# A change to a kernel

A Trainium2 kernel in raw Bass. Each change is traced through the code before it is run; then its result is given, and at the end why.

## The inputs

From the reference program:

~~~python
kernel_name = 'mk_macaron_d1_jaxref_r4_0ed17a'
~~~

The reference program's inputs, by name, type and shape:

~~~text
L0_attn_x: float32 [4, 1024, 512]
L0_attn_W_in: float32 [2048, 512]
L0_attn_conv_w: float32 [1024, 4]
L0_attn_conv_b: float32 [1024]
L0_attn_Wx: float32 [160, 1024]
L0_attn_dt_ln_w: float32 [128]
L0_attn_b_ln_w: float32 [16]
L0_attn_c_ln_w: float32 [16]
L0_attn_Wdt: float32 [1024, 128]
L0_attn_dt_bias: float32 [1024]
L0_attn_A: float32 [1024, 16]
L0_attn_D: float32 [1024]
L0_attn_Wout: float32 [512, 1024]
L0_ffn_gate_w: float32 [1408, 512]
L0_ffn_up_w: float32 [1408, 512]
L0_ffn_down_w: float32 [512, 1408]
L0_ffn_gate_s: float32 [1408]
L0_ffn_up_s: float32 [1408]
L0_ffn_down_s: float32 [512]
~~~

## The kernel

This version passes the check below. Parts that the changes do not touch are left out, as marked.

~~~python
from contextlib import ExitStack
import numpy as np
import concourse.bass as bass
from concourse import mybir
P = 128
TC = 512
NCH = 8
H = 512
NI = 8
N = 16
J = 11
R = 128
HALO = 3
SLOTS = 3
DWELL = 12.0
LAG = 3
CUT = 4
ROUND = ("ffn1", "prep_in", "post", "prep_dt", "ffn2")
NT = 2
RANK = {"z": {}, "l": dict(pe=0, act=0, dve=0, pool=0), "c": dict(act=1, dve=1, pool=1),
        "m": dict(pe=1, act=1, dve=1, pool=1), "d": dict(act=2, dve=2, pool=2),
        "t": dict(pe=0, dve=3, act=3), "s": dict(act=4, dve=4, pool=4)}
GU, DN, WIN, WO = 0, 2 * J, 3 * J, 3 * J + 16
NPIECE = 3 * J + 16 + 8
EPS = 1e-5
F32 = mybir.dt.float32
F32R = mybir.dt.float32r
ALU = mybir.AluOpType
ACT = mybir.ActivationFunctionType
C_GS, C_US, C_DS, C_CW, C_CB, C_DTB, C_D, C_A = 0, 11, 22, 26, 58, 66, 74, 82
C_TLN = 210
NCONST = 211
class Counter:
    def __init__(self, handle):
        self.handle = handle
        self.n = 0
    def up(self, by):
        self.n += by
        return (self, self.n)
def span(eng, n, block):
    if eng == "pe":
        return 0.107 if block else max(n, 64) / 2400.0
    if eng == "act":
        return 0.22 + n / 1200.0
    if eng == "dve":
        return 0.12 + n / 960.0
    return 0.12 + n / 460.0
class Thread:
    def __init__(self, rank, streams, counter, name, engines):
        self.rank = rank
        self.streams = streams
        self.c = {e: counter(f"{name}_{e}") for e in engines}
    def put(self, eng, key, waits, fn, sem, time, table=None):
        waits = [w for w in waits if w is not None]
        self.streams.setdefault((eng, key), (self.rank, []))[1].append((waits, fn, sem, time, table))
    def op(self, eng, fn, *waits, n=TC, table=None):
        done = self.c[eng].up(1)
        self.put(eng, id(self), waits, fn, (self.c[eng], 1), span(eng, n, False), table)
        return done
    def matmul(self, fn, *waits, n=TC, block=False, last=False):
        done = self.c["pe"].up(1) if last else None
        self.put("pe", id(self), waits, fn, (self.c["pe"], 1) if last else None, span("pe", n, block))
        return done
    def dma(self, counter, out, in_, *waits):
        done = counter.up(16)
        size = 4
        for d in out.shape:
            size *= d
        self.put("sp", id(counter), waits, lambda e: e.dma_start(out, in_), (counter, 16), size / 370e3)
        return done
def merge(streams, start):
# ... lines 72 to 74 left out
    table = [None]
    switched = [0.0]
    dma = [0.0]
# ... lines 78 to 84 left out
    while left:
        best = None
        for eng, those in by_engine.items():
            free = clock.get(eng, 0.0)
            for rank, k in those:
                items = streams[k][1]
                h = heads[k]
                if h == len(items):
                    continue
                waits, _, _, _, tab = items[h]
                at = free
                for c, v in waits:
                    if v <= start.get(c, 0):
                        continue
# ... lines 99 to 102 left out
                else:
# ... lines 104 to 107 left out
                    if best is None or cost < best[0]:
                        best = (cost, at, eng, k)
        assert best is not None, "the streams wait for each other"
        _, at, eng, k = best
        waits, fn, sem, time, tab = streams[k][1][heads[k]]
        heads[k] += 1
        left -= 1
        order.setdefault(eng, []).append((waits, fn, sem, at))
        if eng == "sp":
            clock[eng] = at + 0.06
# ... lines 118 to 134 left out
def play(eng, items, passed):
    for waits, fn, sem, _ in items:
        for counter, value in waits:
            if passed.get(counter, 0) < value:
                passed[counter] = value
                eng.wait_ge(counter.handle, value)
        ins = fn(eng)
        if sem is not None:
            ins.then_inc(sem[0].handle, sem[1])
def macaron(nc, x_in, wp_in, wx_in, wdt_in, const_in, lnw_in, ds_in, ident_in, out):
    ctx = ExitStack()
    with ctx:
        def sb(name, shape, dt=F32):
            return ctx.enter_context(nc.sbuf_tensor(name, shape, dt))
        counters = []
        def counter(name):
            counters.append(Counter(ctx.enter_context(nc.semaphore(name))))
            return counters[-1]
        def dram(name, shape, dt=F32):
            return nc.dram_tensor(name, shape, dt).ap()
        wsp = dram("wsp", [NPIECE, P, 2, 512])
        xn_d = [dram(f"xn{s}_d", [NCH * TC, H]) for s in range(3)]
        x2_d = dram("x2_d", [NCH * TC, H])
        x3_d = dram("x3_d", [NCH * TC, H])
        u_d = dram("u_d", [NCH, NI, P, TC])
        sg_d = dram("sg_d", [NCH, NI, P, TC])
        xd_d = dram("xd_d", [NCH, NI, P, TC])
        dl_d = dram("dl_d", [NCH, NI, P, TC])
        du_d = dram("du_d", [NCH, NI, P, TC])
        b_d = dram("b_d", [NCH, N, TC])
        y_d = dram("y_d", [NCH * TC, NI * P])
        wring = sb("wring", [P, SLOTS, 2, 512], F32R)
        wxs = sb("wxs", [P, 2, NI, R + 2 * N], F32R)
        wdts = sb("wdts", [P, 2, NI * P], F32R)
        xnb = sb("xnb", [P, 4, H])
        xT = sb("xT", [P, 2, 4, TC], F32R)
        act = sb("act", [P, 2, J, TC], F32R)
        th = sb("th", [P, 2, TC])
        aa = sb("aa", [P, 3, TC])
        hd = sb("hd", [P, 3, TC])
        tb = sb("tb", [P, 8, TC])
        hb = sb("hb", [P, 2, TC + 4])
        ssb = sb("ssb", [P, 4, R + 2 * N])
        ssq = sb("ssq", [P, 4, 3])
        rr = sb("rr", [P, 4, 3])
        bn = sb("bn", [P, 4, 32])
        bT = sb("bT", [P, P])
        st = sb("st", [P, 4, 6])
        mv = sb("mv", [P, 4, 2])
        ve = sb("ve", [P, 4])
        rs = sb("rs", [P, 4])
        mhalf = sb("mhalf", [P, 12])
        hsave = sb("hsave", [P, NI, 4])
        cst = sb("cst", [P, NCONST])
        csh = sb("csh", [P, 11 + 11 + 4 + 40])
        lnw = sb("lnw", [P, 2 * N])
        ident = sb("ident", [P, P])
        losum = sb("losum", [P, WIN])
        lored = sb("lored", [P, 4])
        flag = sb("flag", [1, 1])
        sp3 = sb("sp3", [P, 5, TC])
        dls = sb("dls", [P, 4, TC])
        dus = sb("dus", [P, 4, TC])
        bring = sb("bring", [P, 2, TC])
        sbuf = sb("sbuf", [P, 3, 4, TC])
        acc = sb("acc", [P, 4, 512])
        dsb = sb("dsb", [P, H])
        carry = sb("carry", [P, N, NI])
        cT = sb("cT", [P, 4, 4, N])
        pm = [ctx.enter_context(nc.psum_tensor(f"pm{i}", [P, 512], F32)) for i in range(6 - NT)]
        pa = [ctx.enter_context(nc.psum_tensor(f"pa{i}", [P, 512], F32)) for i in range(2)]
        pt = [ctx.enter_context(nc.psum_tensor(f"pt{i}", [P, 512], F32)) for i in range(NT)]
        streams = {}
        ENG = ("act", "dve", "pool", "pe")
        Z = Thread(RANK["z"], streams, counter, "z", ENG)
        M = Thread(RANK["m"], streams, counter, "m", ENG)
        L = Thread(RANK["l"], streams, counter, "l", ENG)
        D = Thread(RANK["d"], streams, counter, "d", ENG)
        S = Thread(RANK["s"], streams, counter, "s", ENG)
        T = Thread(RANK["t"], streams, counter, "t", ENG)
        C = Thread(RANK["c"], streams, counter, "c", ENG)
        threads = (Z, M, L, D, S, T, C)
        def ld(name, n=1):
            return [counter(f"{name}{i}") for i in range(n)]
        l_const, l_w, l_wst = ld("l_const"), ld("l_w", SLOTS), ld("l_wst", 4)
        l_xn, l_x, st_x, st_xn = ld("l_xn")[0], ld("l_x")[0], ld("st_x")[0], ld("st_xn")[0]
        st_u, st_g, st_dl, l_u = ld("st_u", 2), ld("st_g", 2), ld("st_dl", 2), ld("l_u", 2)
        st_b, l_y, l_g = ld("st_b")[0], ld("l_y", 4), ld("l_g", 3)
        l_dl, l_du, l_b, st_y = ld("l_dl", 4), ld("l_du", 4), ld("l_b", 2), ld("st_y", 2)
        st_xd, l_xd, l_ud, st_du = ld("st_xd", 3), ld("l_xd", 2), ld("l_ud", 2), ld("st_du", 2)
        stores = []
        def col(i, n=1):
            return cst[:, i:i + n]
        H_GS, H_US, H_DS, H_CW, H_CB = 0, 11, 22, 26, 58
        hc = lambda i: csh[:, i:i + 1]
        c0 = l_const[0]
        for dst, src in ((cst[:, :], const_in), (ident[:, :], ident_in),
# ... lines 232 to 236 left out
        Z.op("dve", lambda e: e.tensor_tensor(csh[:, 11:22], csh[:, 0:11], col(C_US, 11), ALU.mult), t_h1)
        t_dsb = Z.op("dve", lambda e: e.tensor_scalar(dsb[:, :], dsb[:, :], 0.5, None, ALU.mult))
        t_csh = Z.op("dve", lambda e: e.tensor_scalar(csh[:, 22:66], col(C_DS, 44), 0.5, None, ALU.mult))
        def stats(tt, t_x):
            t = L.op("dve", lambda e: e.bn_stats(st[:, tt, :], tb[:, 4 + tt, :]), t_x)
            return L.op("dve", lambda e: e.bn_aggr(mv[:, tt, :], st[:, tt, :]), t, n=16)
        def normalise(free, ln_out, s, c, t_mv):
            t = L.op("dve", lambda e: e.tensor_scalar(ve[:, :], mv[:, :, 1], EPS, None, ALU.add), t_mv, n=16)
            t = L.op("pool", lambda e: e.tensor_tensor(rs[:, :], ve[:, :], mhalf[:, 0:4], ALU.pow), t, t_half, n=900)
            for tt in range(4):
                t_xn = L.op("dve", lambda e, tt=tt: e.tensor_scalar(
                    tb[:, tt, :], tb[:, 4 + tt, :], mv[:, tt, 0:1], rs[:, tt:tt + 1],
                    ALU.subtract, ALU.mult), t, *free.get("tb0", ()), n=TC // 2)
            dst = xn_d[s][c * TC:(c + 1) * TC, :].rearrange("(t p) h -> p t h", p=P)
            ln_out[s, c] = L.dma(st_xn, dst, tb[:, 0:4, :], t_xn)
            free["tb0"] = (ln_out[s, c],)
            free["tb4"] = free.get("tb4", ()) + (t_xn,)
            return t_xn
        def pre_norm(free, ln_out, c):
            t = M.dma(l_x, tb[:, 4:8, :], x_in[c * TC:(c + 1) * TC, :].rearrange("(t p) h -> p t h", p=P),
                      *free.get("tb4", ()))
            for tt in range(4):
                t_mv = stats(tt, t)
            free["tb4"] = ()
            normalise(free, ln_out, 0, c, t_mv)
# ... lines 262 to 285 left out
            def load_raw(n):
                raw_tok[n] = Z.dma(l_raw[n % 4], sbuf[:, 0, n % 4, :], wp_in[n], raw_free[n % 4])
# ... lines 288 to 321 left out
        def build(light):
# ... lines 323 to 341 left out
            def piece(n):
                k = ring_pos[1]
                assert plan[k][0] == n, (k, plan[k], n)
                while ring_pos[0] < min(k + SLOTS, len(plan)):
                    if ring_pos[0] >= SLOTS and ring_pos[0] - SLOTS >= k:
                        break
                    ring_load()
                ring_pos[1] += 1
                return k % SLOTS, ring_tok[k]
            def release(slot, tok):
                t_slot_free[slot] = tok
            bank_n = [0]
            bank_free = [()] * (6 - NT)
            def bank():
                b = bank_n[0] % (6 - NT)
                bank_n[0] += 1
                return b, bank_free[b]
            PARTS = ((0, 0), (0, 1), (1, 0))
            HALF = ((0, 0), (0, 1))
            def mm(b, lhs, rhs, nk, n, waits, pairs=PARTS):
                total = len(pairs) * nk
                i = 0
                for pw, px in pairs:
                    for k in range(nk):
                        i += 1
                        f = lambda e, pw=pw, px=px, k=k, first=(i == 1), end=(i == total): e.matmul(
                            pm[b][:, 0:n], lhs(pw, k), rhs(px, k), start=first, stop=end)
                        t = M.matmul(f, *(waits if i == 1 else ()), n=n, last=(i == total))
                return t
            def turn(b, blocks, waits):
                for i, (dst, src) in enumerate(blocks):
                    f = lambda e, dst=dst, src=src: e.matmul(dst, src, ident[:, :], is_transpose=True,
                                                             start=True, stop=True)
                    w = tuple(waits) if i == 0 else ()
                    t = M.matmul(f, *w, block=True, last=(i == len(blocks) - 1))
                return t
            free = {}
            def freed(name):
                return free.get(name, ())
            def split(b_or_src, hi, lo, t_src, hi_eng="act", lo_eng="dve", waits=()):
                t_hi = M.op(hi_eng, lambda e: e.activation(hi, b_or_src, ACT.Copy), t_src, *waits)
                t_lo = M.op(lo_eng, lambda e: e.tensor_tensor(lo, b_or_src, hi, ALU.subtract), t_hi)
                return t_hi, t_lo
            def load_xn(s, c, ready):
                src = xn_d[s][c * TC:(c + 1) * TC, :].rearrange("(t p) h -> p t h", p=P)
                return M.dma(l_xn, xnb[:, :, :], src, *freed("xnb"), *ready)
            def make_xT(t_in, src=xnb):
                toks = []
                for k in range(4):
                    b, w = bank()
                    t = turn(b, [(pm[b][:, t * P:(t + 1) * P], src[:, t, k * P:(k + 1) * P])
                                 for t in range(4)], (t_in, *w))
                    t_hi, t_lo = split(pm[b][:, :], xT[:, 0, k, :], xT[:, 1, k, :], t, waits=freed("xT"))
                    bank_free[b] = (t_hi, t_lo)
                    toks += [t_hi, t_lo]
# ... lines 397 to 404 left out
            free.update(first_free)
            def tail(nk, first_piece, scale, t_act, x_src, x_dst, s, c, last_out=False):
                t_x = M.dma(l_x, tb[:, 4:8, :], x_src[c * TC:(c + 1) * TC, :].rearrange("(t p) h -> p t h", p=P),
                            *freed("tb4"), *x_ready.get((id(x_src), c), ()))
# ... lines 409 to 455 left out
            def ffn(first, c):
                s_in, s_out = (0, 1) if first else (2, None)
                t_xT = make_xT(xn_tok.pop((s_in, c)))
                prefetch()
                a_tok = []
                for j in range(J):
                    r, q = j % 3, j % 2
                    slot, t_w = piece(GU + 2 * j)
                    b, w = bank()
                    t = gemm(b, slot, t_w, w, t_xT, 0 if light else None)
                    t_th = M.op("act", lambda e, b=b, q=q, j=j: e.activation(
                        th[:, q, :], pm[b][:, :], ACT.Tanh, scale=hc(H_GS + j)), t, *freed(("th", q)), table="tanh")
                    t_a = M.op("dve", lambda e, b=b, r=r, q=q: e.scalar_tensor_tensor(
                        aa[:, r, :], th[:, q, :], 1.0, pm[b][:, :], ALU.add, ALU.mult), t_th, *freed(("aa", r)))
                    free["th", q] = (t_a,)
                    bank_free[b] = (t_a,)
                    if not light:
                        slot, t_w = piece(GU + 2 * j + 1)
                    b, w = bank()
                    t = gemm(b, slot, t_w, w, t_xT, 1 if light else None)
                    t_h = M.op("dve", lambda e, b=b, r=r, j=j: e.scalar_tensor_tensor(
                        hd[:, r, :], aa[:, r, :], hc(H_US + j), pm[b][:, :], ALU.mult, ALU.mult),
                        t, t_a, *freed(("hd", r)))
                    bank_free[b] = (t_h,)
                    free["aa", r] = (t_h,)
                    t_hi, t_lo = split(hd[:, r, :], act[:, 0, j, :], act[:, 1, j, :], t_h, lo_eng="pool", waits=freed("act"))
                    free["hd", r] = (t_hi, t_lo)
                    a_tok.append((t_hi, t_lo))
                free["xT"] = (t,)
                if first:
                    tail(J, DN, None, a_tok, x_in, x2_d, 1, c)
                else:
                    tail(J, DN, None, a_tok, x3_d, out, None, c, last_out=True)
            def gemm(b, slot, t_w, w, t_xT, half=None):
                t = mm(b, lambda p, k: wring[:, slot, p if half is None else half, k * P:(k + 1) * P],
                       lambda p, k: xT[:, p, k, :], 4, TC, (t_w, *w, *t_xT), PARTS if half is None else HALF)
                if half != 0:
                    release(slot, t)
                return t
# ... lines 495 to 497 left out
            def prep_in(c):
# ... lines 499 to 503 left out
                prefetch(0 if c == 0 else 1)
                u_tok, g_tok = [], []
                for i in range(NI):
                    r = i % 2
                    slot, t_w = piece(WIN + i)
                    b, w = bank()
                    t = gemm(b, slot, t_w, w, t_xT)
                    t_h = M.op("act", lambda e, b=b, r=r: e.activation(
                        hb[:, r, HALO:HALO + TC], pm[b][:, :], ACT.Copy), t, *freed(("hb", r)))
                    bank_free[b] = (t_h,)
                    if even:
                        t_halo = C.op("dve", lambda e, r=r: e.memset(hb[:, r, 0:HALO], 0.0), *freed(("hb", r)), n=1)
                        hs_tok[i] = C.op("dve", lambda e, r=r, i=i: e.tensor_copy(
                            hsave[:, i, 0:HALO], hb[:, r, TC:TC + HALO]), t_h, n=1)
                    else:
                        t_halo = C.op("dve", lambda e, r=r, i=i: e.tensor_copy(
                            hb[:, r, 0:HALO], hsave[:, i, 0:HALO]), t_h, hs_tok[i], *freed(("hb", r)), n=1)
                    cw = lambda k, i=i: hc(H_CW + 4 * i + k)
                    t_c = C.op("dve", lambda e, r=r, i=i, cw=cw: e.tensor_scalar(
                        aa[:, r, :], hb[:, r, 0:TC], cw(0), hc(H_CB + i), ALU.mult, ALU.add),
                        t_h, t_halo, *freed(("aa", r)), n=350)
                    for k in range(1, 4):
                        t_c = C.op("dve", lambda e, r=r, k=k, cw=cw: e.scalar_tensor_tensor(
                            aa[:, r, :], hb[:, r, k:k + TC], cw(k), aa[:, r, :], ALU.mult, ALU.add), t_c)
                    free["hb", r] = (t_c, hs_tok[i])
                    t_th = C.op("act", lambda e, r=r: e.activation(th[:, 0, :], aa[:, r, :], ACT.Tanh),
                                t_c, *freed(("th", 0)), table="tanh")
                    t_u = C.op("dve", lambda e, r=r: e.scalar_tensor_tensor(
                        hd[:, r, :], th[:, 0, :], 1.0, aa[:, r, :], ALU.add, ALU.mult), t_th, *freed(("hd", r)))
                    free["th", 0] = free["aa", r] = (t_u,)
                    t_hi = C.op("act", lambda e, r=r, i=i: e.activation(act[:, 0, i, :], hd[:, r, :], ACT.Copy),
                                t_u, *freed("act"))
                    t_lo = C.op("pool", lambda e, r=r, i=i: e.tensor_tensor(
                        act[:, 1, i, :], hd[:, r, :], act[:, 0, i, :], ALU.subtract), t_hi)
                    t_st = C.dma(st_u[r], u_d[c, i], hd[:, r, :], t_u)
                    u_tok.append(t_st)
                    free["hd", r] = (t_hi, t_lo, t_st)
                    slot, t_w = piece(WIN + NI + i)
                    b, w = bank()
                    t = gemm(b, slot, t_w, w, t_xT)
# ... lines 544 to 574 left out
                for tt in range(4):
                    L.op("dve", lambda e, tt=tt: e.tensor_scalar(
                        ssb[:, tt, 0:R], ssb[:, tt, 0:R], rr[:, tt, 0:1], None, ALU.mult), t_rr, n=R)
                    L.op("dve", lambda e, tt=tt: e.scalar_tensor_tensor(
                        bn[:, tt, 0:N], ssb[:, tt, R:R + N], rr[:, tt, 1:2], lnw[:, 0:N], ALU.mult, ALU.mult),
                        *freed("bn"), n=N)
                    t_ct = L.op("dve", lambda e, tt=tt: e.scalar_tensor_tensor(
                        cT[:, c % 4, tt, :], ssb[:, tt, R + N:R + 2 * N], rr[:, tt, 2:3], lnw[:, N:2 * N],
                        ALU.mult, ALU.mult), *cT_free.get(c % 4, ()), n=N)
                free["rr"] = (t_ct,)
                halves[c] = (t_ct, u_tok)
                post_ready[c] = (u_tok, g_tok)
            def prep_dt(c):
                t_ct, u_tok = halves.pop(c)
                b, w = bank()
                t = turn(b, [(pm[b][:, tt * P:(tt + 1) * P], ssb[:, tt, 0:R]) for tt in range(4)],
                         (t_ct, *w))
                free["ssb"] = (t,)
                t_hi, t_lo = split(pm[b][:, :], act[:, 0, NI, :], act[:, 1, NI, :], t, waits=freed("act"))
                bank_free[b] = (t_hi, t_lo)
                b, w = bank()
                t = turn(b, [(pm[b][:, 0:P], bn[:, :, :].rearrange("p a b -> p (a b)"))], w)
                free["bn"] = (t,)
                t_bt = M.op("act", lambda e, b=b: e.activation(bT[:, :], pm[b][:, 0:P], ACT.Copy),
                            t, *freed("bT"), n=P)
                bank_free[b] = (t_bt,)
                for tt in range(4):
                    t_bs = M.dma(st_b, b_d[c, :, tt * P:(tt + 1) * P], bT[32 * tt:32 * tt + N, :], t_bt)
                free["bT"] = (t_bs,)
                x_tok = []
                for i in range(NI):
                    r = i % 3
                    b, w = bank()
                    t = mm(b, lambda p, k, i=i: wdts[:, p, i * P:(i + 1) * P], lambda p, k: act[:, p, NI, :],
                           1, TC, (*w, t_hi, t_lo))
                    t_x = M.op("act", lambda e, b=b, r=r, i=i: e.activation(
                        hd[:, r, :], pm[b][:, :], ACT.Identity, bias=col(C_DTB + i)), t, *freed(("hd", r)))
                    bank_free[b] = (t_x,)
                    t_st = M.dma(st_xd[r], xd_d[c, i], hd[:, r, :], t_x)
                    x_tok.append(t_st)
                    free["hd", r] = (t_st,)
                free["act"] = free["act"] + (t,)
                d_tok = []
                for i in range(NI):
                    v = i % 2
                    X_, E_, W_ = sp3[:, v, :], sp3[:, 4, :], sp3[:, 2 + v, :]
                    t_x = D.dma(l_xd[v], X_, xd_d[c, i], x_tok[i], *freed(("spX", v)))
                    t_e = D.op("act", lambda e, X_=X_, E_=E_, W_=W_: e.activation(E_, X_, ACT.Abs), t_x, *freed("spE"))
                    t_e = D.op("act", lambda e, X_=X_, E_=E_, W_=W_: e.activation(E_, E_, ACT.Exp, scale=-1.0), t_e)
                    t_w = D.op("act", lambda e, X_=X_, E_=E_, W_=W_: e.activation(W_, E_, ACT.Identity, bias=1.0), t_e, *freed(("spW", v)))
                    t_q = D.op("dve", lambda e, X_=X_, E_=E_, W_=W_: e.scalar_tensor_tensor(
                        W_, W_, 1.0, E_, ALU.subtract, ALU.subtract), t_w)
                    t_l = D.op("act", lambda e, X_=X_, E_=E_, W_=W_: e.activation(E_, E_, ACT.Ln, bias=1.0), t_q, table="ln")
                    t_l = D.op("dve", lambda e, X_=X_, E_=E_, W_=W_: e.tensor_tensor(E_, E_, W_, ALU.subtract), t_l)
                    t_u = D.dma(l_ud[v], W_, u_d[c, i], u_tok[i], t_l)
                    t_d = D.op("dve", lambda e, X_=X_, E_=E_, W_=W_: e.scalar_tensor_tensor(
                        X_, X_, 0.0, E_, ALU.max, ALU.add), t_l)
                    free["spE"] = (t_d,)
                    t_du = D.op("pool", lambda e, X_=X_, E_=E_, W_=W_: e.tensor_tensor(W_, X_, W_, ALU.mult), t_d, t_u)
                    t_s1 = D.dma(st_dl[v], dl_d[c, i], X_, t_d)
                    t_s2 = D.dma(st_du[v], du_d[c, i], W_, t_du)
                    free["spX", v] = (t_s1, t_du)
                    free["spW", v] = (t_s2,)
                    d_tok.append((t_s1, t_s2))
                scan_ready[c] = (d_tok, t_bs, t_ct)
            def post(c):
                u_tok, g_tok = post_ready[c]
                y_tok = y_ready[c]
                a_tok = []
                for i in range(NI):
                    r, q, v = i % 3, i % 2, i % 4
                    w0 = freed("tb0") if i < 4 else ()
                    ysl = tb[:, v, :].rearrange("p (t n) -> p t n", t=4)
                    t_y = M.dma(l_y[v], ysl, y_d[c * TC:(c + 1) * TC, i * P:(i + 1) * P].rearrange(
                        "(t p) n -> p t n", p=P), y_tok[i // 4], *w0, *freed(("yb", v)))
                    t_u = M.dma(l_u[q], th[:, q, :], u_d[c, i], u_tok[i], *freed(("th", q)))
                    t_g = M.dma(l_g[r], aa[:, r, :], sg_d[c, i], g_tok[i], *freed(("aa", r)))
                    b, w = bank()
                    t = turn(b, [(pm[b][:, tt * P:(tt + 1) * P], ysl[:, tt, :]) for tt in range(4)], (t_y, *w))
                    free["yb", v] = (t,)
                    t_m = M.op("dve", lambda e, b=b, q=q, r=r, i=i: e.scalar_tensor_tensor(
                        hd[:, r, :], th[:, q, :], col(C_D + i), pm[b][:, :], ALU.mult, ALU.add),
                        t, t_u, *freed(("hd", r)))
                    bank_free[b] = (t_m,)
                    free["th", q] = (t_m,)
                    t_h = M.op("dve", lambda e, r=r: e.tensor_tensor(
                        hd[:, r, :], hd[:, r, :], aa[:, r, :], ALU.mult), t_m, t_g)
                    free["aa", r] = (t_h,)
                    t_hi, t_lo = split(hd[:, r, :], act[:, 0, i, :], act[:, 1, i, :], t_h, lo_eng="pool", waits=freed("act"))
                    free["hd", r] = (t_hi, t_lo)
                    a_tok.append((t_hi, t_lo))
                free["tb0"] = freed("tb0") + (t,)
                for v in range(4):
                    free["yb", v] = ()
                tail(NI, WO, 0.5, a_tok, x2_d, x3_d, 2, c)
            y_ready = {}
            sfree = {}
            bload = {}
            def sf(name):
                return sfree.get(name, ())
            cT_free = {}
            turn_no = [0]
            pt_no = [0]
            def scan(c):
                d_tok, t_b, t_ct = scan_ready[c]
                second = c % 2 == 1
                g0 = turn_no[0]
                dl_tok, du_tok, b_tok = {}, {}, {}
                def load_d(ig, k):
                    dl_tok[ig, k] = S.dma(l_dl[k], dls[:, k, :], dl_d[c, 4 * ig + k], d_tok[4 * ig + k][0],
                                          *sf(("dl", k)))
                def load_u(ig, k):
                    du_tok[ig, k] = S.dma(l_du[k], dus[:, k, :], du_d[c, 4 * ig + k], d_tok[4 * ig + k][1],
                                          *sf("du"))
                def load_b(g):
                    s2 = (g0 + g) % 2
                    b_tok[g] = S.dma(l_b[s2], bring[:, s2, :], b_d[c, g % N:g % N + 1, :].broadcast_to([P, TC]),
                                     t_b, *sf(("b", s2)))
# ... lines 693 to 696 left out
                for g in range(2 * N):
# ... lines 698 to 710 left out
                    if n == N - 1:
                        sfree["du"] = (t_p,)
                        if ig == 0:
                            for k in range(4):
                                load_u(1, k)
                    for k in range(4):
                        i = 4 * ig + k
                        pb = k % 2
                        t_e = S.op("act", lambda e, k=k, i=i, pb=pb, n=n: e.activation(
                            pa[pb][:, :], dls[:, k, :], ACT.Exp, scale=col(C_A + i * N + n)),
                            dl_tok[ig, k], *sf(("pa", pb)))
                        if n == N - 1:
                            sfree["dl", k] = (t_e,)
                            if ig == 0:
                                load_d(1, k)
                        init = carry[:, n, i:i + 1] if second else 0.0
                        d = sbuf[:, s3, k, :]
                        t_sc = S.op("dve", lambda e, d=d, pb=pb, init=init: e.tensor_tensor_scan(
                            d, pa[pb][:, :], d, init, ALU.mult, ALU.add), t_e, t_ps[k],
                            *(sf("carry") if second else ()))
                        sfree["pa", pb] = (t_sc,)
                    t_c = None
                    if second:
                        sfree["carry_rd"] = (t_sc,)
                    else:
                        t_c = S.op("act", lambda e, s3=s3, ig=ig, n=n: e.activation(
                            carry[:, n, 4 * ig:4 * ig + 4], sbuf[:, s3, :, TC - 1], ACT.Copy),
                            t_sc, *sf("carry_rd"), n=4)
                        sfree["carry"] = (t_c,)
                    for tt in range(4):
# ... lines 741 to 761 left out
                    if n == N - 1:
                        t_s = T.dma(st_y[ig], y_d[c * TC:(c + 1) * TC, ig * 512:(ig + 1) * 512].rearrange(
                            "(t p) n -> p t n", p=P), acc[:, :, :], t_a)
                        sfree["acc"] = (t_s,)
                        y_ready.setdefault(c, []).append(t_s)
                cT_free[c % 4] = (t_a,)
                turn_no[0] += 2 * N
            hs_tok = [None] * NI
            t_small = [None]
            xn_tok = {}
            order = []
            for c in range(NCH + LAG):
                m = [(k, c - (LAG if k in ("post", "ffn2") else 0)) for k in ROUND]
                order += [(kind, k) for kind, k in m if 0 <= k < NCH]
            for kind, c in order:
                if kind[:3] == "ffn":
                    if light:
                        plan.extend((GU + 2 * j, "pair") for j in range(J))
                        plan.extend((DN + k, "pair") for k in range(0, J - 1, 2))
                        plan.append((DN + J - 1, "one"))
                    else:
                        plan.extend((n, "both") for n in range(GU, WIN))
# ... lines 784 to 789 left out
            KIND = dict(ffn1=0, prep_in=1, ffn2=2)
            want = [(KIND[k], c) for k, c in order if k in KIND and (k, c) != ("prep_in", 0)]
            def prefetch(step=1):
                at[0] += step
                if at[0] < len(want) and want[at[0]] in ln_out:
                    xn_tok[want[at[0]]] = load_xn(*want[at[0]], (ln_out[want[at[0]]],))
            def need_xn(key):
                if key not in xn_tok:
                    xn_tok[key] = load_xn(*key, (ln_out[key],))
# ... lines 799 to 806 left out
            for i in range(3):
                sfree["sb", i] = tuple(t for p in part_free for t in p)
            stage = dict(ffn1=lambda c: ffn(True, c), ffn2=lambda c: ffn(False, c), prep_in=prep_in,
                         prep_dt=prep_dt, post=post)
            for kind, c in order:
                if kind == "post":
                    scan(c)
                if kind in KIND and (kind, c) != ("prep_in", 0):
                    need_xn((KIND[kind], c))
                stage[kind](c)
# ... lines 817 to 819 left out
        orders = {}
# ... lines 821 to 833 left out
        block = ctx.enter_context(nc.Block())
# ... lines 835 to 850 left out
        def _(e):
            run(e, "sp")
        @block.scalar
        def _(e):
            run(e, "act")
        @block.vector
        def _(e):
            run(e, "dve")
        @block.gpsimd
        def _(e):
            run(e, "pool")
        @block.tensor
        def _(e):
            run(e, "pe")
def _cols(v, n):
    return np.ascontiguousarray(np.asarray(v).reshape(n, P).T)
def _pieces(w, rows, kk):
    return np.asarray(w).reshape(rows, P, kk, P).transpose(0, 3, 2, 1).reshape(rows, P, kk * P)
def kernel(**inputs):
# ... lines 870 to 891 left out
    args = [nc.dram_tensor(k, v.shape, mybir.dt.from_np(v.dtype), kind="ExternalInput").ap()
            for k, v in arrays.items()]
    out = nc.dram_tensor("out", [NCH * TC, H], F32, kind="ExternalOutput").ap()
# ... lines 895 to 898 left out
~~~

## The check

Each version is built for the chip and then run in the instruction-level simulator with its race detector on. The run must end, and the outputs must be finite and agree with the reference within bounds. A version can fail by a data race, a semaphore race, a deadlock, NaN or inf, wrong values, a read of memory that it has not written, or a refusal by the build. The simulator fills memory that was never written with NaN and refuses most reads of bytes that still belong to an earlier tile.

## Change 1, to the kernel above

~~~diff
--- before.py
+++ after.py
@@ -14,8 +14,8 @@
 SLOTS = 3
 DWELL = 12.0
 LAG = 3
-CUT = 4
-ROUND = ("ffn1", "prep_in", "post", "prep_dt", "ffn2")
+CUT = 2
+ROUND = (("ffn1", 0), ("dt3", 1), ("prep_in", 0), ("dt0", 0), ("post", LAG), ("dt1", 0), ("ffn2", LAG), ("dt2", 0))
 NT = 2
 RANK = {"z": {}, "l": dict(pe=0, act=0, dve=0, pool=0), "c": dict(act=1, dve=1, pool=1),
         "m": dict(pe=1, act=1, dve=1, pool=1), "d": dict(act=2, dve=2, pool=2),
@@ -39,12 +39,12 @@
         return (self, self.n)
 def span(eng, n, block):
     if eng == "pe":
-        return 0.107 if block else max(n, 64) / 2400.0
+        return max(n / 2400.0, 0.107)
     if eng == "act":
         return 0.22 + n / 1200.0
     if eng == "dve":
-        return 0.12 + n / 960.0
-    return 0.12 + n / 460.0
+        return 0.14 + n / 960.0
+    return 0.13 + n / 455.0
 class Thread:
     def __init__(self, rank, streams, counter, name, engines):
         self.rank = rank
@@ -158,7 +158,6 @@
         x3_d = dram("x3_d", [NCH * TC, H])
         u_d = dram("u_d", [NCH, NI, P, TC])
         sg_d = dram("sg_d", [NCH, NI, P, TC])
-        xd_d = dram("xd_d", [NCH, NI, P, TC])
         dl_d = dram("dl_d", [NCH, NI, P, TC])
         du_d = dram("du_d", [NCH, NI, P, TC])
         b_d = dram("b_d", [NCH, N, TC])
@@ -173,7 +172,7 @@
         aa = sb("aa", [P, 3, TC])
         hd = sb("hd", [P, 3, TC])
         tb = sb("tb", [P, 8, TC])
-        hb = sb("hb", [P, 2, TC + 4])
+        tsT = sb("tsT", [P, 2, TC], F32R)
         ssb = sb("ssb", [P, 4, R + 2 * N])
         ssq = sb("ssq", [P, 4, 3])
         rr = sb("rr", [P, 4, 3])
@@ -183,6 +182,7 @@
         mv = sb("mv", [P, 4, 2])
         ve = sb("ve", [P, 4])
         rs = sb("rs", [P, 4])
+        nb = sb("nb", [P, 4])
         mhalf = sb("mhalf", [P, 12])
         hsave = sb("hsave", [P, NI, 4])
         cst = sb("cst", [P, NCONST])
@@ -192,7 +192,9 @@
         losum = sb("losum", [P, WIN])
         lored = sb("lored", [P, 4])
         flag = sb("flag", [1, 1])
-        sp3 = sb("sp3", [P, 5, TC])
+        spx = sb("spx", [P, 2, TC])
+        spe = sb("spe", [P, 2, TC])
+        spw = sb("spw", [P, 2, TC])
         dls = sb("dls", [P, 4, TC])
         dus = sb("dus", [P, 4, TC])
         bring = sb("bring", [P, 2, TC])
@@ -218,10 +220,10 @@
             return [counter(f"{name}{i}") for i in range(n)]
         l_const, l_w, l_wst = ld("l_const"), ld("l_w", SLOTS), ld("l_wst", 4)
         l_xn, l_x, st_x, st_xn = ld("l_xn")[0], ld("l_x")[0], ld("st_x")[0], ld("st_xn")[0]
-        st_u, st_g, st_dl, l_u = ld("st_u", 2), ld("st_g", 2), ld("st_dl", 2), ld("l_u", 2)
+        st_u, st_g, st_dl, l_u = ld("st_u", 2), ld("st_g", 2), ld("st_dl")[0], ld("l_u", 2)
         st_b, l_y, l_g = ld("st_b")[0], ld("l_y", 4), ld("l_g", 3)
         l_dl, l_du, l_b, st_y = ld("l_dl", 4), ld("l_du", 4), ld("l_b", 2), ld("st_y", 2)
-        st_xd, l_xd, l_ud, st_du = ld("st_xd", 3), ld("l_xd", 2), ld("l_ud", 2), ld("st_du", 2)
+        l_ud, st_du = ld("l_ud")[0], ld("st_du")[0]
         stores = []
         def col(i, n=1):
             return cst[:, i:i + n]
@@ -243,10 +245,12 @@
         def normalise(free, ln_out, s, c, t_mv):
             t = L.op("dve", lambda e: e.tensor_scalar(ve[:, :], mv[:, :, 1], EPS, None, ALU.add), t_mv, n=16)
             t = L.op("pool", lambda e: e.tensor_tensor(rs[:, :], ve[:, :], mhalf[:, 0:4], ALU.pow), t, t_half, n=900)
+            t = L.op("dve", lambda e: e.scalar_tensor_tensor(
+                nb[:, :], mv[:, :, 0], -1.0, rs[:, :], ALU.mult, ALU.mult), t, n=4)
             for tt in range(4):
-                t_xn = L.op("dve", lambda e, tt=tt: e.tensor_scalar(
-                    tb[:, tt, :], tb[:, 4 + tt, :], mv[:, tt, 0:1], rs[:, tt:tt + 1],
-                    ALU.subtract, ALU.mult), t, *free.get("tb0", ()), n=TC // 2)
+                t_xn = L.op("act", lambda e, tt=tt: e.activation(
+                    tb[:, tt, :], tb[:, 4 + tt, :], ACT.Identity, bias=nb[:, tt:tt + 1],
+                    scale=rs[:, tt:tt + 1]), t, *free.get("tb0", ()))
             dst = xn_d[s][c * TC:(c + 1) * TC, :].rearrange("(t p) h -> p t h", p=P)
             ln_out[s, c] = L.dma(st_xn, dst, tb[:, 0:4, :], t_xn)
             free["tb0"] = (ln_out[s, c],)
@@ -508,29 +512,27 @@
                     slot, t_w = piece(WIN + i)
                     b, w = bank()
                     t = gemm(b, slot, t_w, w, t_xT)
-                    t_h = M.op("act", lambda e, b=b, r=r: e.activation(
-                        hb[:, r, HALO:HALO + TC], pm[b][:, :], ACT.Copy), t, *freed(("hb", r)))
-                    bank_free[b] = (t_h,)
+                    cw = lambda k, i=i: hc(H_CW + 4 * i + k)
+                    t_c = C.op("act", lambda e, b=b, r=r, i=i, cw=cw: e.activation(
+                        aa[:, r, :], pm[b][:, :], ACT.Identity, bias=hc(H_CB + i), scale=cw(3)),
+                        t, *freed(("aa", r)))
                     if even:
-                        t_halo = C.op("dve", lambda e, r=r: e.memset(hb[:, r, 0:HALO], 0.0), *freed(("hb", r)), n=1)
-                        hs_tok[i] = C.op("dve", lambda e, r=r, i=i: e.tensor_copy(
-                            hsave[:, i, 0:HALO], hb[:, r, TC:TC + HALO]), t_h, n=1)
-                    else:
-                        t_halo = C.op("dve", lambda e, r=r, i=i: e.tensor_copy(
-                            hb[:, r, 0:HALO], hsave[:, i, 0:HALO]), t_h, hs_tok[i], *freed(("hb", r)), n=1)
-                    cw = lambda k, i=i: hc(H_CW + 4 * i + k)
-                    t_c = C.op("dve", lambda e, r=r, i=i, cw=cw: e.tensor_scalar(
-                        aa[:, r, :], hb[:, r, 0:TC], cw(0), hc(H_CB + i), ALU.mult, ALU.add),
-                        t_h, t_halo, *freed(("aa", r)), n=350)
+                        hs_tok[i] = C.op("dve", lambda e, b=b, i=i: e.tensor_copy(
+                            hsave[:, i, 0:HALO], pm[b][:, TC - HALO:TC]), t_c, n=1)
                     for k in range(1, 4):
-                        t_c = C.op("dve", lambda e, r=r, k=k, cw=cw: e.scalar_tensor_tensor(
-                            aa[:, r, :], hb[:, r, k:k + TC], cw(k), aa[:, r, :], ALU.mult, ALU.add), t_c)
-                    free["hb", r] = (t_c, hs_tok[i])
-                    t_th = C.op("act", lambda e, r=r: e.activation(th[:, 0, :], aa[:, r, :], ACT.Tanh),
-                                t_c, *freed(("th", 0)), table="tanh")
-                    t_u = C.op("dve", lambda e, r=r: e.scalar_tensor_tensor(
-                        hd[:, r, :], th[:, 0, :], 1.0, aa[:, r, :], ALU.add, ALU.mult), t_th, *freed(("hd", r)))
-                    free["th", 0] = free["aa", r] = (t_u,)
+                        t_c = C.op("dve", lambda e, b=b, r=r, k=k, cw=cw: e.scalar_tensor_tensor(
+                            aa[:, r, k:TC], pm[b][:, 0:TC - k], cw(3 - k), aa[:, r, k:TC], ALU.mult, ALU.add),
+                            t_c)
+                        if not even:
+                            t_c = C.op("dve", lambda e, i=i, r=r, k=k, cw=cw: e.scalar_tensor_tensor(
+                                aa[:, r, 0:k], hsave[:, i, HALO - k:HALO], cw(3 - k), aa[:, r, 0:k],
+                                ALU.mult, ALU.add), t_c, hs_tok[i], n=1)
+                    t_th = C.op("act", lambda e, b=b, r=r: e.activation(pm[b][:, :], aa[:, r, :], ACT.Tanh),
+                                t_c, table="tanh")
+                    t_u = C.op("dve", lambda e, b=b, r=r: e.scalar_tensor_tensor(
+                        hd[:, r, :], pm[b][:, :], 1.0, aa[:, r, :], ALU.add, ALU.mult), t_th, *freed(("hd", r)))
+                    free["aa", r] = (t_u,)
+                    bank_free[b] = (t_u,)
                     t_hi = C.op("act", lambda e, r=r, i=i: e.activation(act[:, 0, i, :], hd[:, r, :], ACT.Copy),
                                 t_u, *freed("act"))
                     t_lo = C.op("pool", lambda e, r=r, i=i: e.tensor_tensor(
@@ -583,15 +585,17 @@
                         ALU.mult, ALU.mult), *cT_free.get(c % 4, ()), n=N)
                 free["rr"] = (t_ct,)
                 halves[c] = (t_ct, u_tok)
+                scan_ready[c] = [None] * NI, [None], t_ct
                 post_ready[c] = (u_tok, g_tok)
-            def prep_dt(c):
-                t_ct, u_tok = halves.pop(c)
+            tsT_tok = {}
+            def dt0(c):
+                t_ct, u_tok = halves[c]
                 b, w = bank()
                 t = turn(b, [(pm[b][:, tt * P:(tt + 1) * P], ssb[:, tt, 0:R]) for tt in range(4)],
                          (t_ct, *w))
                 free["ssb"] = (t,)
-                t_hi, t_lo = split(pm[b][:, :], act[:, 0, NI, :], act[:, 1, NI, :], t, waits=freed("act"))
-                bank_free[b] = (t_hi, t_lo)
+                tsT_tok[c] = split(pm[b][:, :], tsT[:, 0, :], tsT[:, 1, :], t, waits=freed("tsT"))
+                bank_free[b] = tsT_tok[c]
                 b, w = bank()
                 t = turn(b, [(pm[b][:, 0:P], bn[:, :, :].rearrange("p a b -> p (a b)"))], w)
                 free["bn"] = (t,)
@@ -601,42 +605,46 @@
                 for tt in range(4):
                     t_bs = M.dma(st_b, b_d[c, :, tt * P:(tt + 1) * P], bT[32 * tt:32 * tt + N, :], t_bt)
                 free["bT"] = (t_bs,)
-                x_tok = []
-                for i in range(NI):
-                    r = i % 3
+                scan_ready[c][1][0] = t_bs
+                softplus(c, 0)
+            def softplus(c, part):
+                u_tok = halves[c][1]
+                i0 = 2 * part
+                for k in range(2):
+                    i = i0 + k
                     b, w = bank()
-                    t = mm(b, lambda p, k, i=i: wdts[:, p, i * P:(i + 1) * P], lambda p, k: act[:, p, NI, :],
-                           1, TC, (*w, t_hi, t_lo))
-                    t_x = M.op("act", lambda e, b=b, r=r, i=i: e.activation(
-                        hd[:, r, :], pm[b][:, :], ACT.Identity, bias=col(C_DTB + i)), t, *freed(("hd", r)))
+                    t = mm(b, lambda p, kk, i=i: wdts[:, p, i * P:(i + 1) * P], lambda p, kk: tsT[:, p, :],
+                           1, TC, (*w, *tsT_tok[c]))
+                    t_x = M.op("act", lambda e, b=b, k=k, i=i: e.activation(
+                        spx[:, k, :], pm[b][:, :], ACT.Identity, bias=col(C_DTB + i)), t, *freed("spX"))
                     bank_free[b] = (t_x,)
-                    t_st = M.dma(st_xd[r], xd_d[c, i], hd[:, r, :], t_x)
-                    x_tok.append(t_st)
-                    free["hd", r] = (t_st,)
-                free["act"] = free["act"] + (t,)
-                d_tok = []
-                for i in range(NI):
-                    v = i % 2
-                    X_, E_, W_ = sp3[:, v, :], sp3[:, 4, :], sp3[:, 2 + v, :]
-                    t_x = D.dma(l_xd[v], X_, xd_d[c, i], x_tok[i], *freed(("spX", v)))
-                    t_e = D.op("act", lambda e, X_=X_, E_=E_, W_=W_: e.activation(E_, X_, ACT.Abs), t_x, *freed("spE"))
-                    t_e = D.op("act", lambda e, X_=X_, E_=E_, W_=W_: e.activation(E_, E_, ACT.Exp, scale=-1.0), t_e)
-                    t_w = D.op("act", lambda e, X_=X_, E_=E_, W_=W_: e.activation(W_, E_, ACT.Identity, bias=1.0), t_e, *freed(("spW", v)))
-                    t_q = D.op("dve", lambda e, X_=X_, E_=E_, W_=W_: e.scalar_tensor_tensor(
-                        W_, W_, 1.0, E_, ALU.subtract, ALU.subtract), t_w)
-                    t_l = D.op("act", lambda e, X_=X_, E_=E_, W_=W_: e.activation(E_, E_, ACT.Ln, bias=1.0), t_q, table="ln")
-                    t_l = D.op("dve", lambda e, X_=X_, E_=E_, W_=W_: e.tensor_tensor(E_, E_, W_, ALU.subtract), t_l)
-                    t_u = D.dma(l_ud[v], W_, u_d[c, i], u_tok[i], t_l)
-                    t_d = D.op("dve", lambda e, X_=X_, E_=E_, W_=W_: e.scalar_tensor_tensor(
-                        X_, X_, 0.0, E_, ALU.max, ALU.add), t_l)
-                    free["spE"] = (t_d,)
-                    t_du = D.op("pool", lambda e, X_=X_, E_=E_, W_=W_: e.tensor_tensor(W_, X_, W_, ALU.mult), t_d, t_u)
-                    t_s1 = D.dma(st_dl[v], dl_d[c, i], X_, t_d)
-                    t_s2 = D.dma(st_du[v], du_d[c, i], W_, t_du)
-                    free["spX", v] = (t_s1, t_du)
-                    free["spW", v] = (t_s2,)
-                    d_tok.append((t_s1, t_s2))
-                scan_ready[c] = (d_tok, t_bs, t_ct)
+                if part == 3:
+                    free["tsT"] = (t,)
+                n = 2 * TC
+                t_e = D.op("act", lambda e: e.activation(spe[:, :, :], spx[:, :, :], ACT.Abs), t_x, *freed("spE"), n=n)
+                t_e = D.op("act", lambda e: e.activation(spe[:, :, :], spe[:, :, :], ACT.Exp, scale=-1.0), t_e,
+                           n=n, table="tanh")
+                t_w = D.op("act", lambda e: e.activation(spw[:, :, :], spe[:, :, :], ACT.Identity, bias=1.0), t_e,
+                           *freed("spW"), n=n)
+                t_q = D.op("dve", lambda e: e.scalar_tensor_tensor(
+                    spw[:, :, :], spw[:, :, :], 1.0, spe[:, :, :], ALU.subtract, ALU.subtract), t_w, n=n)
+                t_l = D.op("act", lambda e: e.activation(spe[:, :, :], spe[:, :, :], ACT.Ln, bias=1.0), t_q,
+                           n=n, table="ln")
+                t_l = D.op("dve", lambda e: e.tensor_tensor(spe[:, :, :], spe[:, :, :], spw[:, :, :], ALU.subtract),
+                           t_l, n=n)
+                t_u = D.dma(l_ud, spw[:, :, :], u_d[c, i0:i0 + 2].rearrange("k p n -> p k n"),
+                            u_tok[i0], u_tok[i0 + 1], t_l)
+                t_d = D.op("dve", lambda e: e.scalar_tensor_tensor(
+                    spx[:, :, :], spx[:, :, :], 0.0, spe[:, :, :], ALU.max, ALU.add), t_l, n=n)
+                free["spE"] = (t_d,)
+                t_du = D.op("pool", lambda e: e.tensor_tensor(spw[:, :, :], spx[:, :, :], spw[:, :, :], ALU.mult),
+                            t_d, t_u, n=n)
+                t_s1 = D.dma(st_dl, dl_d[c, i0:i0 + 2].rearrange("k p n -> p k n"), spx[:, :, :], t_d)
+                t_s2 = D.dma(st_du, du_d[c, i0:i0 + 2].rearrange("k p n -> p k n"), spw[:, :, :], t_du)
+                free["spX"] = (t_s1, t_du)
+                free["spW"] = (t_s2,)
+                for k in range(2):
+                    scan_ready[c][0][i0 + k] = (t_s1, t_s2)
             def post(c):
                 u_tok, g_tok = post_ready[c]
                 y_tok = y_ready[c]
@@ -653,12 +661,12 @@
                     t = turn(b, [(pm[b][:, tt * P:(tt + 1) * P], ysl[:, tt, :]) for tt in range(4)], (t_y, *w))
                     free["yb", v] = (t,)
                     t_m = M.op("dve", lambda e, b=b, q=q, r=r, i=i: e.scalar_tensor_tensor(
-                        hd[:, r, :], th[:, q, :], col(C_D + i), pm[b][:, :], ALU.mult, ALU.add),
-                        t, t_u, *freed(("hd", r)))
-                    bank_free[b] = (t_m,)
+                        pm[b][:, :], th[:, q, :], col(C_D + i), pm[b][:, :], ALU.mult, ALU.add),
+                        t, t_u)
                     free["th", q] = (t_m,)
-                    t_h = M.op("dve", lambda e, r=r: e.tensor_tensor(
-                        hd[:, r, :], hd[:, r, :], aa[:, r, :], ALU.mult), t_m, t_g)
+                    t_h = M.op("dve", lambda e, b=b, r=r: e.tensor_tensor(
+                        hd[:, r, :], pm[b][:, :], aa[:, r, :], ALU.mult), t_m, t_g, *freed(("hd", r)))
+                    bank_free[b] = (t_h,)
                     free["aa", r] = (t_h,)
                     t_hi, t_lo = split(hd[:, r, :], act[:, 0, i, :], act[:, 1, i, :], t_h, lo_eng="pool", waits=freed("act"))
                     free["hd", r] = (t_hi, t_lo)
@@ -676,7 +684,7 @@
             turn_no = [0]
             pt_no = [0]
             def scan(c):
-                d_tok, t_b, t_ct = scan_ready[c]
+                d_tok, (t_b,), t_ct = scan_ready[c]
                 second = c % 2 == 1
                 g0 = turn_no[0]
                 dl_tok, du_tok, b_tok = {}, {}, {}
@@ -718,7 +726,7 @@
                         pb = k % 2
                         t_e = S.op("act", lambda e, k=k, i=i, pb=pb, n=n: e.activation(
                             pa[pb][:, :], dls[:, k, :], ACT.Exp, scale=col(C_A + i * N + n)),
-                            dl_tok[ig, k], *sf(("pa", pb)))
+                            dl_tok[ig, k], *sf(("pa", pb)), table="tanh")
                         if n == N - 1:
                             sfree["dl", k] = (t_e,)
                             if ig == 0:
@@ -727,7 +735,7 @@
                         d = sbuf[:, s3, k, :]
                         t_sc = S.op("dve", lambda e, d=d, pb=pb, init=init: e.tensor_tensor_scan(
                             d, pa[pb][:, :], d, init, ALU.mult, ALU.add), t_e, t_ps[k],
-                            *(sf("carry") if second else ()))
+                            *(sf("carry") if second else ()), n=2 * TC)
                         sfree["pa", pb] = (t_sc,)
                     t_c = None
                     if second:
@@ -771,7 +779,7 @@
             xn_tok = {}
             order = []
             for c in range(NCH + LAG):
-                m = [(k, c - (LAG if k in ("post", "ffn2") else 0)) for k in ROUND]
+                m = [(k, c - lag) for k, lag in ROUND]
                 order += [(kind, k) for kind, k in m if 0 <= k < NCH]
             for kind, c in order:
                 if kind[:3] == "ffn":
@@ -807,7 +815,8 @@
             for i in range(3):
                 sfree["sb", i] = tuple(t for p in part_free for t in p)
             stage = dict(ffn1=lambda c: ffn(True, c), ffn2=lambda c: ffn(False, c), prep_in=prep_in,
-                         prep_dt=prep_dt, post=post)
+                         dt0=dt0, dt1=lambda c: softplus(c, 1), dt2=lambda c: softplus(c, 2),
+                         dt3=lambda c: softplus(c, 3), post=post)
             for kind, c in order:
                 if kind == "post":
                     scan(c)
~~~

### Trace

1. The diff in order:
- `CUT`, `ROUND`: a new round with `dt0`..`dt3` in place of `prep_dt`, each entry carrying a lag.
- `span`: cost estimates only.
- `xd_d` removed. `hb` becomes `tsT` [P,2,TC] F32R, `nb` [P,4] is added, and `sp3` becomes `spx`/`spe`/`spw`, each [P,2,TC].
- Semaphores: `st_dl`, `l_ud`, `st_du` become single; `st_xd`, `l_xd` go.
- `normalise`: the normalising write of `tb[:, tt]` moves to ACT, with bias `nb` and scale `rs`.
- `prep_in`: the convolution reads `pm[b]` directly, and tanh writes back into `pm[b]`.
- `dt0`/`softplus`: two rows at a time, with no DRAM round trip of x.
- `post`: the intermediate stays in `pm[b]`.
- `scan`: unpacking, a table label, a cost.
- Order construction and the stage table.

2. Does SBUF still fit? Old buffers `hb` 4128 + `sp3` 10240 = 14368 bytes per partition. New: 4096 + 12288 + 16 = 16400, growth 2032. Large buffers: wring 12288, wxs 10240, wdts 8192, xnb 8192, xT 16384, act 45056, th 4096, aa 6144, hd 6144, tb 16384, tsT 4096, ssb 2560 give 139776. Small ones (ssq through flag, nb included) give 3372, so 143148. Adding sp* 12288, dls 8192, dus 8192, bring 4096, sbuf 24576, acc 8192, dsb 2048, carry 512, cT 1024 gives 212268. The Trainium skill's SBUF page leaves about 208 KiB after the descriptor scratch. The margin is about 560 bytes. Rounding each tensor up to 32 bytes adds about 212; rounding to 64 adds about 532. Both fit, though tightly.

3. `normalise`. `nb` is written by DVE after waiting for the Pool `rs`; ACT waits for `nb`, so it has `rs` too. Arithmetic: rs·x − mean·rs, as before. Could the next call overwrite `nb` or `rs` while ACT reads? `free["tb4"] = free.get("tb4", ()) + (t_xn,)` gates the next load of `tb[:, 4:8]`, and that load feeds the next statistics. `t_xn` is now an L ACT count whose last value covers all four. The store of `tb[:, 0:4]` waits for `t_xn`, and the ACT writes wait for `tb0`. The middle of `tail` is left out.

4. `prep_in`, even chunk, i=0. ACT writes `aa[:,0]` = cw(3)·pm + bias. DVE copies `pm[b][:, 509:512]` into `hsave` after `t_c`. Taps k=1,2,3 add cw(3−k)·pm[0:512−k] into aa[k:512], each waiting on the previous one. Does tanh overwrite `pm[b]` before the halo copy has read it? Tanh waits for the last C DVE count, which is later than `hs_tok[i]` on the same counter. The copy is therefore included.

5. Odd chunk, k=2: aa[0:2] += cw(1)·hsave[1:3]. Output 0 needs h[−2] = hsave[1]; output 1 needs h[−1] = hsave[2]. Indices match, and k=3 uses hsave[0:3]. It waits for `t_c, hs_tok[i]`. The next even chunk rewrites `hsave` behind an ACT op gated by `freed(("aa", r))`, a later C DVE count; the WAR is ordered.

6. Can two engines meet in one bank here? ACT reads, then DVE copy and taps, then ACT tanh writes (fp32), then DVE `t_u`: each hand-over has a wait. `bank_free[b] = (t_u,)` gates the next PE write, whose `start` is true. Each tap has one PSUM tensor input, which the Trainium skill's PSUM page allows.

7. ACT now reads `csh[:, 22:66]`, made by the DVE op giving `t_csh`. No printed line waits for that token explicitly. The first use, prep_in(0), follows the whole of ffn1(0), whose DVE work feeds the xT that this gemm reads. The printed lines offer no route to a read ahead of it, although the startup join is left out.

8. Removed waits in `prep_in`: `hb` frees disappear with the buffer, `th[0]` frees because `th` is not touched in the value branch. The gate branch is partly left out.

9. `dt0(c)`: `split` into `tsT` waits `freed("tsT")`, set by part 3. Round c runs dt3(c−1) before dt0(c), so chunk c's overwrite waits for the last PE read of c−1, and that PE count covers parts 0–2. `tsT` gets hi and lo before `mm` reads, through `*tsT_tok[c]`. `act` slot NI is no longer used, so dropping its PE token exposes nothing.

10. `softplus(c,0)`: both `spx` writes wait for `spX`; Abs waits for the k=1 token, covering k=0. Exp, Identity, DVE subtract, Ln, DVE subtract form one chain. The `u_d` load into `spw` waits for `t_l`, after DVE's last read of `spw`. `t_d` overwrites `spx` after Abs has read it. Part 1: `spX` = (t_s1, t_du), `spE` = t_d, `spW` = t_s2. All three buffers are guarded. Late binding: `b, k, i` are defaults, and the `mm` lambdas bind `i`.

11. Single semaphores: can two DMAs on `st_dl` be in flight? The next `t_s1` depends on t_x, which waited for the previous `t_s1`. For `st_du` and `l_ud` the next use follows `t_w`, which waited for `t_s2`, itself behind t_du and t_u. One in flight each, so no ambiguous count.

12. Are tokens complete before `scan`? scan(c−3) is generated at round c; dt3(c−3) was generated at round c−2. For chunk 7, dt3 is in round 8 and scan in round 10. `[None]*NI` is fully filled, and `(t_b,)` unpacks a one-element list. Every wait names an earlier-generated token, so generation order is a valid order for `merge`: no cycle.

13. `post`: `t_m` writes `pm[b]` in place, one PSUM input; `t_h` then reads it, and the bank is freed by `t_h`. The `hd` wait moved to `t_h`, which is now the first writer of `hd`.

14. The relative order of ffn1, prep_in, post, ffn2 is unchanged, so `want`, prefetch and the weight plan keep their sequence. The use of `CUT` and part of the plan loop are left out.

15. No printed step reaches a fault. The riskiest new access is tanh writing `pm[b]` over data that the halo copy reads, closed by tanh's wait on the later C DVE count. Remaining doubts are the margin of about 560 bytes and the unseen use of `CUT`. The forecast is a pass.

Verdict before the run: it passes the check (chance of passing: 80 in 100).

### Result

The version passed the check.

## Why change 1 passed

A near version failed with a data race:

~~~text
PsumBankConflict: PSUM bank conflict (core 0): Activation READ(pm2) and the earlier DVE READ(pm2) both use PSUM bank 2, partitions 0-31, and nothing orders them: the earlier instruction is DVE instruction #130 and engine Activation is only synchronized with DVE instructions through #122.
Prior Instruction I-16896 : DVE TensorCopy wait:S[m_pe]>=45 out=[dt.float32@hsave_set:[[32, 128], [1, 3]]] in=[dt.float32@pm2_set+509:[[512, 128], [1, 3]]]  update:S[c_dve]++1
[cut]
~~~

From that version to this one:

~~~diff
--- before.py
+++ after.py
@@ -519,5 +519,5 @@
                     if even:
                         hs_tok[i] = C.op("dve", lambda e, b=b, i=i: e.tensor_copy(
-                            hsave[:, i, 0:HALO], pm[b][:, TC - HALO:TC]), t, n=1)
+                            hsave[:, i, 0:HALO], pm[b][:, TC - HALO:TC]), t_c, n=1)
                     for k in range(1, 4):
                         t_c = C.op("dve", lambda e, b=b, r=r, k=k, cw=cw: e.scalar_tensor_tensor(
~~~

The version holds because the halo copy is ordered after ScalarE's read of the same PSUM bank. For every `i`, ScalarE now reads `pm[b]` for the convolution's first term, and on an even chunk VectorE copies `pm[b][:, TC - HALO:TC]` into `hsave`. The copy waits on `t_c`, the ScalarE op's own token. The matmul token `t` alone would order it only after the PE.

The near version shows what that wait prevents: its sole difference is that the copy waits on `t`. Its message prints the copy with `wait:S[m_pe]>=45` and no ScalarE wait. Both engines are then free to read pm2 once the gemm ends. The simulator reports Activation READ(pm2) against DVE READ(pm2), bank 2, partitions 0-31, with Activation ordered with VectorE only through #122, before copy #130.

The rule comes from the message and the Trainium skill's PSUM page: two different engines on one bank and 32-partition quadrant collide, reads against reads included, at different columns too. On a chip, not run.

In the earlier kernel only ScalarE read that bank. It copied into `hb`, and VectorE took the halo from `hb` in SBUF after `t_h`. Afterwards the taps, `t_th` and `t_u` each wait on the token before, and `bank_free[b] = (t_u,)` holds off the PE.

The trace in hindsight. Steps 4 and 6 decide it: step 4 has the copy run "after `t_c`", and step 6 finds that each hand-over of the bank has a wait. Step 15 ranks the tanh write over the halo copy as the riskiest access; the near version broke at the earlier pair, ScalarE's first read against the copy.

Step 5 is false in "a later C DVE count" for `i` 0 and 1: the printed ffn code has set `free["aa", r] = (t_h,)`, an M token. The order still follows, since that chain's `t_a` waited on the older free of the same row.

Step 9 is false as worded in "`act` slot NI is no longer used": `ffn` still writes and reads that slot at `j` 8. Only the dt stage stopped using it, so the dropped PE token guarded a read that is gone and the conclusion stands.

The byte sums recount: 212268, margin about 560. The pass settles the space doubt and the use of `CUT` for the simulator. Steps 3, 7, 8 and 14 rested partly on left-out lines.

To carry over. When a change makes a second engine read a PSUM bank directly instead of an SBUF copy, check that the later reader waits on the other engine's access and not only on the matmul, because two reads of one bank and quadrant by different engines already conflict when nothing orders them.
